# A change to a kernel

A Trainium2 kernel in raw Bass. Each change is traced through the code before it is run; then its result is given, and at the end why.

## The inputs

From the reference program:

~~~python
kernel_name = 'mk_decoder_preln_d4_seqx_r8_1f1ff6'
~~~

The reference program's inputs, by name, type and shape:

~~~text
x: float32 [8, 256, 128]
ctx_1024: float32 [8, 512, 128]
mask_BxSxS2_ik1: int32 [8, 256, 512]
mask_SxS2_ik0: int32 [256, 512]
L0_attn_wq: float32 [128, 1024]
L0_attn_wk_down: float32 [128, 64]
L0_attn_wv_down: float32 [128, 64]
L0_attn_wk_up: float32 [32, 128]
L0_attn_wv_up: float32 [32, 128]
L0_attn_wo: float32 [1024, 128]
L0_xattn_w_q: float32 [128, 128]
L0_xattn_w_k: float32 [128, 128]
L0_xattn_w_v: float32 [128, 128]
L0_xattn_w_o: float32 [128, 128]
L0_ffn_gate_w: float32 [16, 128]
L0_ffn_w1: float32 [16, 128, 512]
L0_ffn_w2: float32 [16, 512, 128]
L1_attn_Wq: float32 [8, 128, 16]
L1_attn_bq: float32 [8, 16]
L1_attn_Wk: float32 [8, 128, 16]
L1_attn_bk: float32 [8, 16]
L1_attn_Wv: float32 [8, 128, 16]
L1_attn_bv: float32 [8, 16]
L1_attn_Wc2q: float32 [8, 16, 8]
L1_attn_bc2q: float32 [8, 8]
L1_attn_Wo: float32 [128, 128]
L1_attn_bo: float32 [128]
L1_attn_g1: float32 [128]
L1_attn_beta1: float32 [128]
L1_attn_g2: float32 [128]
L1_attn_beta2: float32 [128]
L1_attn_W1: float32 [128, 512]
L1_attn_b1: float32 [512]
L1_attn_Wm: float32 [512, 8]
L1_attn_bm: float32 [8]
L1_attn_Wqo: float32 [8, 512]
L1_attn_bqo: float32 [512]
L1_attn_W2: float32 [512, 128]
L1_attn_b2: float32 [128]
L1_xattn_Wq: float32 [128, 128]
L1_xattn_bq: float32 [128]
L1_xattn_Wk: float32 [128, 128]
L1_xattn_bk: float32 [128]
L1_xattn_Wv: float32 [128, 128]
L1_xattn_bv: float32 [128]
L1_xattn_Wo: float32 [128, 128]
L1_xattn_bo: float32 [128]
L1_ffn_gate_query: float32 [16, 128]
L1_ffn_log_temp: float32 []
L1_ffn_w1: float32 [16, 128, 512]
L1_ffn_b1: float32 [16, 512]
L1_ffn_w2: float32 [16, 512, 128]
L1_ffn_b2: float32 [16, 128]
L2_attn_Wq: float32 [128, 1024]
L2_attn_Wkv: float32 [128, 512]
L2_attn_Wo: float32 [1024, 128]
L2_attn_bo: float32 [128]
L2_xattn_Wq: float32 [128, 128]
L2_xattn_bq: float32 [128]
L2_xattn_Wk: float32 [128, 128]
L2_xattn_bk: float32 [128]
L2_xattn_Wv: float32 [128, 128]
L2_xattn_bv: float32 [128]
L2_ffn_gate_w: float32 [8, 128]
L2_ffn_expert_gate: float32 [8, 352, 128]
L2_ffn_expert_up: float32 [8, 352, 128]
L2_ffn_expert_down: float32 [8, 128, 352]
L2_ffn_shared_gate: float32 [352, 128]
L2_ffn_shared_up: float32 [352, 128]
L2_ffn_shared_down: float32 [128, 352]
L3_attn_Wa: float32 [3072, 128]
L3_attn_Wout_w: float32 [128, 1024]
L3_attn_Wout_b: float32 [128]
L3_xattn_Wq: float32 [128, 128]
L3_xattn_bq: float32 [128]
L3_xattn_Wk: float32 [128, 128]
L3_xattn_bk: float32 [128]
L3_xattn_Wv: float32 [128, 128]
L3_xattn_bv: float32 [128]
L3_xattn_Wo: float32 [128, 128]
L3_xattn_bo: float32 [128]
L3_ffn_router_w: float32 [32, 128]
L3_ffn_router_b: float32 [32]
L3_ffn_weights1: float32 [32, 128, 32]
L3_ffn_bias1: float32 [32, 32]
L3_ffn_weights2: float32 [32, 32, 128]
L3_ffn_bias2: float32 [32, 128]
~~~

## The kernel

This version passes the check below. Parts that the changes do not touch are left out, as marked.

~~~python
import concourse.bass as bass
from concourse import mybir
from concourse.alu_op_type import AluOpType as ALU
from contextlib import ExitStack
import numpy as np
F32 = mybir.dt.float32
BF16 = mybir.dt.bfloat16
I32 = mybir.dt.int32
U32 = mybir.dt.uint32
ACT = mybir.ActivationFunctionType
AX = mybir.AxisListType.X
P = 128
B = 8
S = 256
QT = S // P
NT = B * QT
KX = 512
EPS = 1e-5
QUARTER = 4
MAX_ROW = 72
STACK = MAX_ROW + 3
M_LATER = 2
M1_AT = 1
RING = 8
BANK = 512
MASKED_FINITE = -1e9
MASKED = -1e30
class Step:
    def __init__(self, sem, per_pass):
        self.sem, self.per_pass = sem, per_pass
    def after(self, b, k):
        return b * self.per_pass + (k + 1)
def wait_step(eng, step, b, k):
    eng.wait_ge(step.sem, step.after(b, k))
class Semaphores:
    def __init__(self, nc, ctx, prefix):
        self.nc, self.ctx, self.prefix, self.used, self.steps = nc, ctx, prefix, [], []
    def __call__(self, name):
        self.used.append(self.ctx.enter_context(self.nc.semaphore(self.prefix + name)))
        return self.used[-1]
    def step(self, name, per_pass):
        self.steps.append(Step(self(name), per_pass))
        return self.steps[-1]
    def start(self, eng):
        for step in self.steps:
            eng.sem_inc(step.sem, 1)
# ... lines 47 to 56 left out
            def _(sp):
                for first, end in runs:
                    sp.sem_clear(range(first, end))
def attention(nc, x_sb, const, w, cfg):
# ... lines 61 to 84 left out
    with ExitStack() as ctx:
        sb = lambda n, s, d=F32: ctx.enter_context(nc.sbuf_tensor(cfg["name"] + n, s, d))
        ps = lambda n, s, d=F32: ctx.enter_context(nc.psum_tensor(cfg["name"] + n, s, d))
# ... lines 88 to 123 left out
        def source(par):
            return sources[:, par if small else 0, :] if cross else xT[:]
        if small:
# ... lines 127 to 129 left out
            q_dram = nc.dram_tensor(cfg["name"] + "q_dram", [5, P, S], BF16)
            k_dram = nc.dram_tensor(cfg["name"] + "k_dram", [3, P, nkeys], BF16)
            m_dram = nc.dram_tensor(cfg["name"] + "m_dram", [2, 3, H, S], BF16)
            one_rows = nc.dram_tensor(cfg["name"] + "one_rows", [H * nkeys], BF16)
# ... lines 134 to 145 left out
        if small:
            inverse = sb("inverse", [P, QT, H])
            heads_out = sb("heads_out", [P, QT, H, hd])
            headsT = sb("headsT", [P, S])
        else:
            sums = sb("sums", [P, 2, S])
# ... lines 152 to 163 left out
        if small:
            items += [("q8", 0, "act")]
        else:
            for c in range(nqc):
# ... lines 168 to 184 left out
        if small:
            items += [("norm", 0, "dve"), ("norm", 1, "dve"), ("headsT", 0, "act")]
        later = {"m": 2, "norm": 3, "headsT": 3}
        if small:
            later["v"] = 4
# ... lines 190 to 193 left out
        def item(kind, which=0):
            return [n for n, i in enumerate(items) if i[0] == kind][which]
        def made(eng, b, n):
            wait_step(eng, full[stage[n]], b, sum(stage[m] == stage[n] for m in range(n + 1)))
        def taken(eng, b, n):
            key = (items[n][2], stage[n])
            wait_step(eng, took[key], b, sum((items[m][2], stage[m]) == key for m in range(n + 1)))
        def took_sem(n):
            return took[items[n][2], stage[n]].sem
        src_loaded = sem.step("src_loaded", 16)
        ln_done = sem.step("ln_done", 3 * QT + 1)
        ln_pool = sem.step("ln_pool", 1)
        qm_done = sem.step("qm_done", H)
        if small:
            q_split = sem.step("q_split", 4)
            k_split = sem.step("k_split", 4)
            q_stored = sem.step("q_stored", 32)
            k_stored = sem.step("k_stored", 16)
            m_stored = [sem.step(f"m_stored_{j}_", 16) for j in range(halves)]
            m_stacked = [sem.step(f"m_stacked_{j}_", 16) for j in range(halves)]
            stacked = [sem.step(f"stacked_{j}_", 6 * 16) for j in range(H // QUARTER)]
        k_turned = sem.step("k_turned", 2 * nkc)
        v_added = sem.step("v_added", nkt)
        masks_in = sem.step("masks_in", 16)
        mask_steps = sem.step("mask_steps", 4 + QT)
        m_steps = sem.step("m_steps", 5 * halves)
        t_full = sem.step("t_full", units)
        exp_done = sem.step("exp_done", units)
        pv_done = sem.step("pv_done", groups)
        if small:
            inverted = sem.step("inverted", QT)
        else:
            sum_steps = sem.step("sum_steps", groups)
        ones_stored, ones_in = sem("ones_stored"), sem("ones_in")
        o_done = sem.step("o_done", groups)
        y_full = sem.step("y_full", 1)
        x_done = sem.step("x_done", QT * (2 if out_bias else 1))
        loads = [(w_q[:], w["w_q"]), (w_k[:], w["w_k"]), (w_v[:], w["w_v"]), (w_o[:], w["w_o"])]
        if rope:
            loads += [(w_qr[:], w["w_qr"]), (w_kr[:], w["w_kr"]), (cos_sin[:], w["cos_sin"])]
        if latent:
            loads += [(k_up[:], w["k_up"]), (v_up[:], w["v_up"])]
        if qk_bias:
            loads += [(b_q[:], w["b_q"]), (b_k[:], w["b_k"]), (b_v[:], w["b_v"].broadcast_to([P, P]))]
        if out_bias:
            loads += [(b_o[:], w["b_o"].broadcast_to([P, P]))]
        nloads = 16 * len(loads)
        mask_loaded = sem("mask_loaded")
        mask_made = sem("mask_made")
        def outputs(g, par):
            if small:
                return ps_o[:, 0, 1:2] if g == groups else ps_o[:, 0, g % 2:g % 2 + 1]
            return ps_o[:, (par * (groups + 1) + g) % 2]
        def two_back(eng, step, b):
            if not (isinstance(b, int) and b == 0):
                wait_step(eng, step, b - 1, 0)
        def order_by_parts():
            front = [("ln", 0), ("ln_rest", 0)]
            for n, it in enumerate(items):
                if it[0] == "m":
                    front.append(("negate", it[1]))
                front.append(("item", n))
            m_first = front.index(("item", item("m")))
            if halves == 2:
                front.remove(("item", item("m", 1)))
                front.insert(m_first + M_LATER, front.pop(m_first))
            rear, g, unread = [], 0, []
            for u in range(units + 4):
                if u < units:
                    rear.append(("scores", u))
                if u == 1:
                    rear.append(("project", 0))
                if u == 2:
                    rear.append(("add", 0))
                rear += [("outputs", k) for k in unread]
                unread = []
                while g < groups and last_unit(g) + 2 <= u:
                    rear.append(("values", g))
                    unread.append(g)
                    g += 1
            both = []
            for i, (kind, k) in enumerate(rear):
                both.append((kind, k, -1 if kind in ("project", "add") else 0))
                if halves == 2 and i == M1_AT:
                    both.append(("item", item("m", 1), 0))
                places = max(1, len(rear) * 9 // 10)
                both += [(f[0], f[1], 1) for j, f in enumerate(front) if min(j * places // len(front), len(rear) - 1) == i]
            return both
        def order_by_slots():
            after_scores = {0: [("negate", 1, 0), ("ln", 0, 2)], 3: [("outputs", 3, -1)], 7: [("outputs", 0, 0)],
                            8: [("negate", 0, 1)], 11: [("outputs", 1, 0)], 15: [("outputs", 2, 0)]}
            between = {1: [("item", item("m", 1), 0)], 2: [("values_second", 3, -1), ("item", item("q8"), 2)], 3: [("item", item("k"), 2)],
                       4: [("item", item("norm", 0), -1)], 5: [("item", item("norm", 1), -1)],
                       6: [("values_second", 0, 0), ("item", item("headsT"), -1)], 10: [("values_second", 1, 0)],
                       14: [("values_second", 2, 0)], 8: [("project", 0, -1)], 9: [("item", item("m", 0), 1)]}
            at_end = {0: [("ln_rest", 0, 2), ("stack", 3, 1)], 1: [("item", item("x"), 2), ("values_first", 3, -1)],
                      2: [("item", item("v"), 1)], 3: [("split", 0, 2)], 5: [("values_first", 0, 0)], 8: [("add", 0, -1)],
                      9: [("values_first", 1, 0)], 10: [("stack", 0, 2)], 11: [("stack", 1, 2)], 12: [("stack", 2, 2)],
                      13: [("values_first", 2, 0)]}
            first = {a: n for n, (kind, a, who) in enumerate(items) if kind == "s"}
            slots = []
            for u in range(units):
                slots.append(("scores", u, 0))
                slots += after_scores.get(u, [])
                slots.append(("item", first[u, 0], 1))
                slots += between.get(u, [])
                slots.append(("item", first[u, 1], 1))
                slots += at_end.get(u, [])
            return slots
        both = order_by_slots() if small else order_by_parts()
        furthest = 2 if small else 1
        rounds = (B - 1 - furthest) // 2
        order = [(k, off) for kind, k, off in both if kind == "item"]
        bank_of, before = {}, {}
        for pos, (n, off) in enumerate(order):
            bank_of[n] = pos % banks
            earlier = [q for q in range(pos) if q % banks == pos % banks]
            wrap = [q for q in range(len(order)) if q % banks == pos % banks]
            if earlier:
                before[n] = (order[earlier[-1]][0], off - order[earlier[-1]][1])
            else:
                before[n] = (order[wrap[-1]][0], off + 1 - order[wrap[-1]][1])
        def previous(n, b):
            last_n, back = before[n]
            steps = 0
            while isinstance(b, int) and not 0 <= b - back < B:
                last_n, back = before[last_n][0], back + before[last_n][1]
                steps += 1
                if steps > 2 * len(items):
                    return None, 0
            return last_n, back
        def passes(eng, emit):
            def straight(seq):
                for kind, k, off in both:
                    if 0 <= seq + off < B:
                        emit(kind, k, seq + off, (seq + off) % 2)
            if masked and small:
                for seq in range(-furthest, B + 1):
                    straight(seq)
                return
            for seq in range(-furthest, 1):
                straight(seq)
            with eng.Fori(0, rounds) as i:
                for c in (1, 2):
                    for kind, k, off in both:
                        emit(kind, k, i * 2 + (c + off), (c + off) % 2)
            for seq in range(2 * rounds + 1, B + 1):
                straight(seq)
        def split(eng, name, steps, b):
            x, r, part = whole[name], rest[name], parts[name]
            zero = const["zero"][:].broadcast_to(list(x.shape))
            eng.tensor_tensor(part[:, 0, :], x[:], zero, ALU.add).then_inc(steps.sem, 1)
            wait_step(eng, steps, b, 1)
            eng.tensor_tensor(r[:], x[:], part[:, 0, :], ALU.subtract).then_inc(steps.sem, 1)
            wait_step(eng, steps, b, 2)
            eng.tensor_tensor(part[:, 1, :], r[:], zero, ALU.add).then_inc(steps.sem, 1)
            wait_step(eng, steps, b, 3)
            eng.tensor_tensor(part[:, 2, :], r[:], part[:, 1, :], ALU.subtract).then_inc(steps.sem, 1)
        with nc.Block() as block:
            @block.sync
            def _(sp):
                sem.start(sp)
                for dst, s in loads:
                    sp.dma_start(dst, s).then_inc(weights, 16)
                if masked and not mask_each:
                    sp.dma_start(mask_in[:, 0, :], w["mask_q"]).then_inc(mask_loaded, 16)
                    sp.wait_ge(mask_made, 1)
                    sp.dma_start(mask_in[:, 0, :], w["mask_k"]).then_inc(mask_loaded, 16)
                if small:
                    sp.dma_start(one_rows[:].rearrange("(p k) -> p k", k=P), const["ones_bf"][0:H * nkeys // P, :]).then_inc(
                        ones_stored, 16)
                    sp.wait_ge(ones_stored, 16)
                    for par in range(2):
                        for i in range(3):
                            sp.dma_start(k_stack[MAX_ROW + i:MAX_ROW + i + 1, par].rearrange("a h k -> a (h k)"),
                                         one_rows[:].rearrange("(a k) -> a k", a=1)).then_inc(ones_in, 16)
                def step(kind, k, b, par):
                    if kind == "ln" and cross:
                        back = 2 if small else 1
                        if not (isinstance(b, int) and b < back):
                            taken(sp, b - back, item("v", -1))
                        sp.dma_start(source(par), w["ctxT"][bass.ds(b, 1)].rearrange("a p k -> p (a k)")).then_inc(
                            src_loaded.sem, 16)
                        if mask_each:
                            wait_step(sp, mask_steps, b, 0)
                            sp.dma_start(mask_in[:], w["masks"][bass.ds(b, 1)].rearrange("a p m k -> p (a m) k")).then_inc(
                                masks_in.sem, 16)
                    if kind == "split":
                        wait_step(sp, q_split, b, 4)
                        sp.dma_start(q_dram[0:3].rearrange("i p k -> p i k"), parts["q"][:]).then_inc(q_stored.sem, 16)
# ... lines 384 to 387 left out
                    if kind == "item" and small and items[k][0] == "m":
# ... lines 389 to 394 left out
                        sp.dma_start(q_stack[MAX_ROW:MAX_ROW + 3, par, heads], m_dram[half][:, heads]).then_inc(
                            m_stacked[half].sem, 16)
                    if kind == "stack":
                        heads = slice(QUARTER * k, QUARTER * (k + 1))
                        if not (isinstance(b, int) and b < 2):
# ... lines 400 to 413 left out
            def _(pool):
# ... lines 415 to 423 left out
                def step(kind, k, b, par):
                    if kind == "ln":
                        wait_step(pool, ln_done, b, QT * 2 + 1)
                        pool.tensor_tensor(rstd[:], mean_var[:, :, 1], const["minus_half"][:, 0:QT],
                                           ALU.pow).then_inc(ln_pool.sem, 1)
                    if kind == "split":
                        for quarter in stacked:
                            wait_step(pool, quarter, b, 0)
                        taken(pool, b, item("q8"))
                        split(pool, "q", q_split, b)
                        taken(pool, b, item("k"))
                        split(pool, "k", k_split, b)
                    if kind == "item" and rope and items[k][0] in "qk":
                        if k == 1:
# ... lines 438 to 447 left out
            def _(dve):
# ... lines 449 to 458 left out
                def step(kind, k, b, par):
                    if kind == "ln":
                        for t in range(QT):
                            dve.bn_stats(stats[:, t, :], x_sb[:, bass.ds(b * QT + t, 1), :]).then_inc(ln_done.sem, 1)
# ... lines 463 to 467 left out
                        dve.tensor_scalar(mean_var[:, :, 1], mean_var[:, :, 1], EPS, None, ALU.add).then_inc(ln_done.sem, 1)
                    if kind == "ln_rest":
                        wait_step(dve, ln_pool, b, 1)
                        wait_step(dve, full[stage[0]], b, 0)
# ... lines 472 to 488 left out
                    if kind == "item" and items[k][2] == "dve":
# ... lines 490 to 519 left out
                        elif kind == "m":
# ... lines 521 to 524 left out
                            dve.tensor_copy(m_rows[:, a, 0 if small else par, :], bank.bitcast(BF16)[:, 0:S]).then_inc(took_sem(n), 1)
                        elif kind == "norm":
                            blocks = bank.rearrange("p (h c) -> p h c", c=32)
                            dve.reciprocal(inverse[:, a, :], blocks[:, :, hd]).then_inc(inverted.sem, 1)
# ... lines 529 to 534 left out
                        else:
# ... lines 536 to 547 left out
                            else:
                                dve.tensor_reduce(mx[:, :, h], bank.rearrange("p (q k) -> p q k", q=QT), AX,
                                                  ALU.max).then_inc(took_sem(n), 1)
                    if kind == "negate":
                        half = k
                        hs = slice(H // halves * half, H // halves * (half + 1))
# ... lines 554 to 567 left out
                        dve.tensor_copy(mparts[:, :, 2, hs], mrest[:, 1, :, hs]).then_inc(m_steps.sem, 1)
                    if kind == "outputs" and not small:
                        g, o = k, outputs(k, par)
                        wait_step(dve, pv_done, b, g + 1)
                        dve.reciprocal(sums[:, g % 2, :], o[:, 1, :]).then_inc(sum_steps.sem, 1)
                        wait_step(dve, sum_steps, b, g + 1)
                        if g == 0:
                            wait_step(dve, y_full, b, 0)
                        dve.tensor_tensor(oT[:, g, :], o[:, 0, :], sums[:, g % 2, :], ALU.mult).then_inc(o_done.sem, 1)
                    if kind == "add":
                        wait_step(dve, y_full, b, 1)
                        for t in range(QT):
                            dve.tensor_tensor(x_sb[:, bass.ds(b * QT + t, 1), :], x_sb[:, bass.ds(b * QT + t, 1), :],
                                              outputs(groups, par)[:, 0, t * P:(t + 1) * P].rearrange("p (a k) -> p a k", a=1),
                                              ALU.add).then_inc(x_done.sem, 1)
                        if out_bias:
# ... lines 584 to 589 left out
            def _(act):
                act.wait_ge(ready, n_ready)
                act.wait_ge(weights, nloads)
                def step(kind, k, b, par):
                    if kind == "item" and items[k][2] == "act":
# ... lines 595 to 600 left out
                        elif kind == "some":
                            act.activation(some_row[:], bank[:, 0:S], ACT.Copy).then_inc(took_sem(n), 1)
                        elif kind == "headsT":
                            wait_step(act, y_full, b, 0)
                            act.activation(headsT[:], bank[:, 0:S], ACT.Copy).then_inc(took_sem(n), 1)
                        elif kind == "lat":
                            act.activation(lat[:], bank[0:64, :].rearrange("p (a s) -> p a s", a=2),
                                           ACT.Copy).then_inc(took_sem(n), 1)
                        elif kind == "q8":
                            wait_step(act, q_split, b, 0)
                            if qk_bias:
# ... lines 612 to 645 left out
                    if kind == "scores":
# ... lines 647 to 656 left out
                        act.activation(pr, pt, ACT.Exp, scale=scale).then_inc(exp_done.sem, 1)
                    if kind == "outputs" and small:
                        wait_step(act, pv_done, b, k + 1)
                        if k == 0:
                            wait_step(act, full[3], b, 0)
                        act.activation(oT[:, k, :], outputs(k, par)[:, 0, :], ACT.Copy).then_inc(o_done.sem, 1)
                passes(act, step)
            @block.tensor
            def _(pe):
# ... lines 666 to 669 left out
                def step(kind, k, b, par):
                    if kind == "item":
# ... lines 672 to 681 left out
                        elif kind == "some":
                            wait_step(pe, mask_steps, b, mask_steps.per_pass)
                            for t in range(QT):
                                last = pe.matmul(bank[:, t * P:(t + 1) * P], const["ones_bf"][:], some_diag[:, t, :],
                                                 start=True, stop=True)
                        elif kind == "norm":
                            wait_step(pe, o_done, b, groups)
                            for g in range(groups):
                                last = pe.transpose(bank[:, g * P:(g + 1) * P], oT[:, g, a * P:(a + 1) * P], const["ident"][:])
                        elif kind == "headsT":
                            taken(pe, b, item("norm", 1))
                            for t in range(QT):
                                last = pe.transpose(bank[:, t * P:(t + 1) * P], heads_out[:, t].rearrange("p h d -> p (h d)"),
                                                    const["ident"][:])
                        elif kind == "lat":
                            taken(pe, b, item("x"))
                            pe.matmul(bank[0:64, 0:S], w_k[:], xT[:], start=True, stop=True)
                            last = pe.matmul(bank[0:64, S:2 * S], w_v[:], xT[:], start=True, stop=True)
                        elif kind in ("q", "q8"):
                            taken(pe, b, item("x"))
                            a = a or 0
# ... lines 703 to 712 left out
                                last = pe.matmul(bank[:, 0:nkeys], w_k[:, a * P:(a + 1) * P], source(par), start=True, stop=True)
                                if rope:
                                    last = pe.matmul(bank[:, S:2 * S], w_kr[:, a * P:(a + 1) * P], source(par), start=True,
                                                     stop=True)
                        elif kind == "v":
                            width = min(BANK, vcols)
                            for j in range(BANK // width):
                                col = a * BANK + j * width
                                t, c0 = col // vcols, col % vcols
                                out = bank[:, j * width:(j + 1) * width]
                                if latent:
                                    last = pe.matmul(out, lat[:, 1, t * P:(t + 1) * P], v_up[:, c0:c0 + width], start=True,
                                                     stop=True)
                                else:
                                    last = pe.matmul(out, source(par)[:, t * P:(t + 1) * P], w_v[:, c0:c0 + width], start=True,
                                                     stop=True)
                        elif kind == "m":
                            wait_step(pe, m_steps, b, 5 * (a + 1))
                            for t in range(QT):
                                last = pe.transpose(bank.bitcast(BF16)[:, t * P:(t + 1) * P],
                                                    mparts[:, t, :, :].rearrange("p a h -> p (a h)"), const["ident_bf"][:])
                        else:
                            h, qt = a
                            if n == first_s:
                                late = [m for m in range(n) if items[m][2] == "act" and stage[m] == 1] if not small else []
                                if late:
                                    taken(pe, b, late[-1])
                                if rope:
                                    wait_step(pe, k_turned, b, 2 * nkc)
                                    wait_step(pe, qm_done, b, H)
                            if small and h % QUARTER == 0 and qt == 0:
                                wait_step(pe, stacked[h // QUARTER], b, 6 * 16)
                            queries = q_stack[0:MAX_ROW, par, h, :] if small else qm[:, par, h, :]
                            keys = k_stack[0:MAX_ROW, par, h, :] if small else kT[:, par, cfg["kchunk"](h), :]
                            for t in ([qt] if qt is not None else range(QT)):
                                seen_keys = P * (t + 1) if causal else nkeys
                                out = bank[:, 0:seen_keys] if qt is not None else bank[:, S * t:S * t + seen_keys]
                                last = pe.matmul(out, queries[:, t * P:(t + 1) * P], keys[:, 0:seen_keys], start=True,
                                                 stop=small or not masked)
                                if masked and not small:
                                    last = pe.matmul(out, const["ident_bf"][:], mask_q[:, t, :], start=False, stop=True)
                                if causal:
                                    last = pe.matmul(out[:, seen_keys - P:seen_keys], const["ident_bf"][:],
                                                     const["causal_q"][:], start=False, stop=True, skip_group_check=True)
                        last.then_inc(full[stage[n]].sem, 1)
                    if kind == "scores":
                        u = k
                        if u % (units // halves) == 0:
                            half = u // (units // halves)
                            if small and isinstance(b, int) and b == 0 and u == 0:
                                pe.wait_ge(ones_in, 6 * 16)
                            if small:
                                wait_step(pe, m_stacked[half], b, 16)
                            else:
                                taken(pe, b, item("m", half))
                        if u >= 2:
                            wait_step(pe, exp_done, b, u - 1)
                        else:
                            wait_step(pe, exp_done, b, 0)
                        for j in range(hpu):
                            h = u * hpu + j
                            for col, t, q0, nq in pieces:
                                out = ps_t[:, u % 2, j * hcols + col:j * hcols + col + nq]
                                queries = q_stack[0:STACK, par, h, :] if small else qm[:, par, h, :]
                                keys = k_stack[0:STACK, par, h, :] if small else kT[:, par, cfg["kchunk"](h), :]
                                last = pe.matmul(out, keys[:, t * P:(t + 1) * P], queries[:, q0:q0 + nq], start=True,
                                          stop=small and not masked)
                                diag = causal
                                if not small:
                                    last = pe.matmul(out, const["max_rows"][:, h, :], m_rows[:, half_of(h), par, q0:q0 + nq],
                                                     start=False, stop=not masked)
                                if masked:
                                    last = pe.matmul(out, const["ident_bf"][:], mask_k[:, par if mask_each else 0, t, q0:q0 + nq], start=False, stop=True)
                                if diag:
                                    last = pe.matmul(out[:, 0:P], const["ident_bf"][:], const["causal_k"][:], start=False,
                                                     stop=True, skip_group_check=True)
                        last.then_inc(t_full.sem, 1)
                    if kind in ("values", "values_first", "values_second"):
                        g = k
                        key_tiles = {"values": range(nkt), "values_first": (0, 1), "values_second": (2, 3)}[kind]
                        if kind != "values_second":
                            wait_step(pe, exp_done, b, last_unit(g) + 1)
                        if small and kind != "values_second":
                            if g == 1:
                                wait_step(pe, x_done, b, 0)
                            if g >= 1:
                                wait_step(pe, o_done, b, g)
                        elif not small and g == 1:
                            wait_step(pe, x_done, b, 0)
                        elif not small:
                            wait_step(pe, o_done, b, max(0, g - 1))
                        for i, (col, t, q0, nq) in enumerate(pieces):
                            if small and i not in key_tiles:
                                continue
                            for j in range(gh):
                                h = g * gh + j
                                u = h // hpu
                                c0 = (h % hpu) * hcols + col
                                prob = p_ring[:, u % RING, c0:c0 + nq]
                                if small:
                                    val, rows = v[:, par, t, h, :], slice(32 * j, 32 * j + 32)
                                else:
                                    hv = cfg["vhead"](h)
                                    val, rows = v[:, par, t, hv * hd:(hv + 1) * hd], slice(hd * j, hd * j + hd)
                                last = pe.matmul(outputs(g, par)[rows, 0, q0:q0 + nq], val, prob, start=(i == 0),
                                                 stop=(i == len(pieces) - 1), skip_group_check=True)
                        if not small:
                            for i, (col, t, q0, nq) in enumerate(pieces):
                                for j in range(gh):
                                    h = g * gh + j
                                    u = h // hpu
                                    c0 = (h % hpu) * hcols + col
                                    prob = p_ring[:, u % RING, c0:c0 + nq]
                                    last = pe.matmul(outputs(g, par)[hd * j:hd * j + hd, 1, q0:q0 + nq], const["ones"][:, 0:hd], prob,
                                                     start=(i == 0), stop=(i == len(pieces) - 1), skip_group_check=True)
                        if kind != "values_first":
                            last.then_inc(pv_done.sem, 1)
                    if kind == "project":
                        if small:
                            taken(pe, b, item("headsT"))
                            if isinstance(b, int) and b == B - 1:
                                wait_step(pe, o_done, b, groups)
                            else:
                                wait_step(pe, o_done, b + 1, 1)
                        else:
                            wait_step(pe, o_done, b, groups)
                        if groups == 1:
                            wait_step(pe, x_done, b, 0)
                        for t in range(QT):
                            if small:
                                last = pe.matmul(outputs(groups, par)[:, 0, t * P:(t + 1) * P], headsT[:, t * P:(t + 1) * P],
                                                 w_o[:, 0, :], start=True, stop=True)
                                continue
                            for g in range(groups):
                                last = pe.matmul(outputs(groups, par)[:, 0, t * P:(t + 1) * P], oT[:, g, t * P:(t + 1) * P],
                                                 w_o[:, g, :], start=(g == 0), stop=(g == groups - 1))
                        last.then_inc(y_full.sem, 1)
                passes(pe, step)
        sem.clear()
def normalize_all(nc, x_sb, xn, xT, const, name, to_dram=None):
    with ExitStack() as ctx:
        sb = lambda n, s, d=F32: ctx.enter_context(nc.sbuf_tensor(name + n, s, d))
        sem = Semaphores(nc, ctx, name)
        stats = sb("stats", [P, NT, 6])
        mean_var = sb("mean_var", [P, NT, 2])
        rstd = sb("rstd", [P, NT])
        if xT is not None:
            ps_x = ctx.enter_context(nc.psum_tensor(name + "ps_x", [P, 4, BANK], F32))
        stat_steps, powered, normed = sem("stat_steps"), sem("powered"), sem("normed")
        turned, copied, stored = sem("turned"), sem("copied"), sem("stored")
        with nc.Block() as block:
            @block.vector
            def _(dve):
                for t in range(NT):
                    dve.bn_stats(stats[:, t, :], x_sb[:, t, :]).then_inc(stat_steps, 1)
                for t in range(NT):
                    dve.wait_ge(stat_steps, t + 1)
                    dve.bn_aggr(mean_var[:, t, :], stats[:, t, :]).then_inc(stat_steps, 1)
                dve.wait_ge(stat_steps, 2 * NT)
                dve.tensor_scalar(mean_var[:, :, 1], mean_var[:, :, 1], EPS, None, ALU.add).then_inc(stat_steps, 1)
                dve.wait_ge(powered, 1)
                for t in range(NT):
                    dve.tensor_scalar(xn[:, t, :], x_sb[:, t, :], mean_var[:, t, 0:1], rstd[:, t:t + 1], ALU.subtract,
                                      ALU.mult).then_inc(normed, 1)
            @block.gpsimd
            def _(pool):
                pool.wait_ge(stat_steps, 2 * NT + 1)
                pool.tensor_tensor(rstd[:], mean_var[:, :, 1], const["minus_half"][:], ALU.pow).then_inc(powered, 1)
            @block.tensor
            def _(pe):
                for t in range(NT if xT is not None else 0):
                    pe.wait_ge(normed, t + 1)
                    pe.transpose(ps_x[:, t // 4, (t % 4) * P:(t % 4 + 1) * P], xn[:, t, :], const["ident"][:]).then_inc(
                        turned, 1)
            @block.scalar
            def _(act):
                for c in range(4 if xT is not None else 0):
                    act.wait_ge(turned, 4 * (c + 1))
                    act.activation(xT[:, c * BANK:(c + 1) * BANK], ps_x[:, c, :], ACT.Copy).then_inc(copied, 1)
            @block.sync
            def _(sp):
                sem.start(sp)
                if to_dram is not None:
                    for what, dst in to_dram:
                        if what == "xn":
                            sp.wait_ge(normed, NT)
                        s = xn if what == "xn" else x_sb
                        sp.dma_start(dst.rearrange("(t p) d -> p t d", p=P), s[:]).then_inc(stored, 16)
                    sp.wait_ge(stored, 16 * len(to_dram))
        sem.clear()
def ffn_argmax_experts(nc, x_sb, const, w, cfg):
    E, HID = 32, 32
    CH = E * HID // P
    EC = P // HID
    NB = NT * P // BANK
    TB = BANK // P
    with ExitStack() as ctx:
        sb = lambda n, s, d=F32: ctx.enter_context(nc.sbuf_tensor(cfg["name"] + n, s, d))
# ... lines 911 to 928 left out
        ps = ctx.enter_context(nc.psum_tensor(cfg["name"] + "ps", [P, 8, BANK], F32))
# ... lines 930 to 937 left out
        LOADED = 16 * len(loads)
        with nc.Block() as block:
            @block.sync
            def _(sp):
                sem.start(sp)
                for dst, s in loads:
                    sp.dma_start(dst, s).then_inc(loaded, 16)
            @block.gpsimd
            def _(pool):
                pool.memset(ohTb[:], 0.0)
                pool.memset(ohT[:], 0.0).then_inc(zeroed, 1)
# ... lines 949 to 1030 left out
def ffn_dense_experts(nc, x_sb, const, w, cfg):
    E, HID = 8, 352
    parts = [(0, P), (P, P), (2 * P, HID - 2 * P)]
    NB = NT * P // BANK
    TB = BANK // P
    U = E + 1
    with ExitStack() as ctx:
        sb = lambda n, s, d=F32: ctx.enter_context(nc.sbuf_tensor(cfg["name"] + n, s, d))
# ... lines 1039 to 1057 left out
        comb_dram = nc.dram_tensor(cfg["name"] + "comb_dram", (NT, E, P), F32, kind="Internal").ap()
        ps = ctx.enter_context(nc.psum_tensor(cfg["name"] + "ps", [P, 8, BANK], F32))
# ... lines 1060 to 1069 left out
        LOADED = 16 * len(loads)
# ... lines 1071 to 1088 left out
                def hidden_products(dve, blk, u):
                    for i, (c0, n) in enumerate(parts):
                        k = 3 * u + i
                        wait_step(dve, g_out, blk, k + 1)
                        wait_step(dve, u_full, blk, k + 1)
                        if i == 0:
                            wait_step(dve, y_full, blk, max(0, u - 1))
                        dve.tensor_tensor(hid[0:n, u % 2, i, :], gated[0:n, k % 2, :], ps[0:n, 2 + k % 2, :], ALU.mult).then_inc(
                            h_out.sem, 1)
                link = [0]
                def chain(ins):
                    link[0] += 1
                    ins.then_inc(route, 1)
                    dve.wait_ge(route, link[0])
                def spread(a):
                    return a.rearrange("p (t a) -> p t a", a=1).broadcast_to([P, NT, E])
# ... lines 1105 to 1172 left out
                def down(blk, u):
                    wait_step(pe, h_out, blk, 3 * u + 3)
                    if u == 0:
                        wait_step(pe, y_out, blk, 0)
                    for i, (c0, n) in enumerate(parts):
                        last = pe.matmul(ps[:, 6, :], w_d[0:n, u, i, :], hid[0:n, u % 2, i, :], start=(u == 0 and i == 0),
                                         stop=(u == U - 1 and i == 2))
                    last.then_inc(y_full.sem, 1)
# ... lines 1181 to 1202 left out
def ffn_capacity_experts(nc, x_sb, const, w, cfg):
    E, HID = 16, 512
    CAP = int(1.25 * NT * P / E)
    HC = HID // P
    PLACES = E * CAP
    HALF = CAP // 2
    PT = PLACES // P
    with ExitStack() as ctx:
        sb = lambda n, s, d=F32: ctx.enter_context(nc.sbuf_tensor(cfg["name"] + n, s, d))
# ... lines 1212 to 1231 left out
        slot_dram = nc.dram_tensor(cfg["name"] + "slot_dram", (PLACES, P), F32, kind="Internal").ap()
        y_dram = nc.dram_tensor(cfg["name"] + "y_dram", (PLACES, P), F32, kind="Internal").ap()
        ps = ctx.enter_context(nc.psum_tensor(cfg["name"] + "ps", [P, 8, BANK], F32))
# ... lines 1235 to 1280 left out
                def chain(ins):
                    link[0] += 1
                    ins.then_inc(route, 1)
                    dve.wait_ge(route, link[0])
                def spread(a):
                    return a.rearrange("p (t a) -> p t a", a=1).broadcast_to([P, NT, E])
                def by_expert(a):
                    return a.rearrange("p (a e) -> p a e", a=1).broadcast_to([P, NT, E])
# ... lines 1289 to 1383 left out
def ffn_choosing_experts(nc, x_sb, const, w, cfg):
    E, HID, CAP, ROUNDS = 16, 512, int(S * 2.0 / 16), 6
    HC = HID // P
    BQ = P // CAP
    J = B // BQ
    ROWS = J * P
    with ExitStack() as ctx:
        sb = lambda n, s, d=F32: ctx.enter_context(nc.sbuf_tensor(cfg["name"] + n, s, d))
# ... lines 1392 to 1394 left out
        xn_dram = nc.dram_tensor(cfg["name"] + "xn_dram", (NT * P, P), F32, kind="Internal").ap()
        sum_dram = nc.dram_tensor(cfg["name"] + "sum_dram", (NT * P, P), F32, kind="Internal").ap()
# ... lines 1397 to 1420 left out
        ps = ctx.enter_context(nc.psum_tensor(cfg["name"] + "ps", [P, 8, BANK], F32))
# ... lines 1422 to 1467 left out
                def spread(a):
                    return a.rearrange("p (t a) -> p t a", a=1).broadcast_to([P, QT * B, E])
# ... lines 1470 to 1601 left out
def attention_fidelity(nc, x_sb, y_all, const, w, name):
    H, HD, NQ = 8, 16, 8
    ratio, eps_cos = 0.5, 1e-8
    QROWS = H * NQ
    with ExitStack() as ctx:
        sb = lambda n, s, d=F32: ctx.enter_context(nc.sbuf_tensor(name + n, s, d))
# ... lines 1608 to 1634 left out
        ps = ctx.enter_context(nc.psum_tensor(name + "ps", [P, 8, BANK], F32))
# ... lines 1636 to 1646 left out
        p_out, o_full = sem.step("p_out", H), sem.step("o_full", 2)
        sum_steps, o_done = sem.step("sum_steps", 4), sem.step("o_done", 2)
        y_full, y_steps = sem.step("y_full", 1), sem.step("y_steps", 1 + QT)
        loads = [(w_q[:], w["w_q"]), (w_k[:], w["w_k"]), (w_v[:], w["w_v"]), (b_q[:], w["b_q"]), (b_k[:], w["b_k"]),
                 (b_v[:], w["b_v"].broadcast_to([P, P])), (w_c[:], w["w_c"]), (b_c[:], w["b_c"]),
                 (b_cr[:], w["b_cr"].broadcast_to([P, QROWS])), (w_o[:], w["w_o"]), (b_o[:], w["b_o"].broadcast_to([P, P]))]
        LOADED = 16 * len(loads)
        with nc.Block() as block:
            @block.sync
            def _(sp):
                sem.start(sp)
                for dst, s in loads:
                    sp.dma_start(dst, s).then_inc(loaded, 16)
# ... lines 1660 to 1680 left out
            def _(dve):
                dve.wait_ge(ready, 4)
                dve.wait_ge(loaded, LOADED)
                with dve.Fori(0, B) as b:
# ... lines 1685 to 1730 left out
                    def weights(h):
                        s = h % 2
                        wait_step(dve, sin_done, b, h + 1)
                        flat = lambda a: a.rearrange("p t k -> p (t k)")
                        dve.scalar_tensor_tensor(flat(fid[:, s]), flat(sine[:, s]), 0.1, flat(fid[:, s]), ALU.mult,
                                                 ALU.mult).then_inc(u_done.sem, 1)
                        wait_step(dve, u_done, b, h + 1)
                        wait_step(dve, mix_done, b, h + 1)
                        dve.tensor_tensor(z[:, h], fid[:, s], mixed[:, s], ALU.add).then_inc(z_done.sem, 1)
                        wait_step(dve, z_done, b, h + 1)
                        dve.tensor_reduce(mx[:, h, :], z[:, h], AX, ALU.max).then_inc(mx_done.sem, 1)
# ... lines 1742 to 1751 left out
                    for g in range(2):
# ... lines 1753 to 1757 left out
                        wait_step(dve, sum_steps, b, 2 * g + 2)
                        dve.tensor_tensor(oT[:, g, :], ps[:, 7 - g, 0:S], sums[:, g, :], ALU.mult).then_inc(o_done.sem, 1)
                    wait_step(dve, y_full, b, 1)
                    dve.tensor_tensor(attn[:], ps[:, 0, 0:S].rearrange("p (t d) -> p t d", t=QT), xn[:], ALU.add).then_inc(
# ... lines 1762 to 1793 left out
            def _(pe):
                pe.wait_ge(ready, 4)
                pe.wait_ge(loaded, LOADED)
                with pe.Fori(0, B) as b:
# ... lines 1798 to 1834 left out
                    def values(g):
                        wait_step(pe, p_out, b, 4 * g + 4)
                        for t in range(QT):
                            for j in range(4):
                                last = pe.matmul(ps[32 * j:32 * j + 32, 7 - g, 0:S], v[:, t, 4 * g + j, :], probT[:, 4 * g + j, t, :],
                                                 start=(t == 0), stop=(t == QT - 1), skip_group_check=True)
                        last.then_inc(o_full.sem, 1)
# ... lines 1842 to 1852 left out
                    values(1)
                    wait_step(pe, o_done, b, 2)
                    for t in range(QT):
                        for g in range(2):
# ... lines 1857 to 1860 left out
def fidelity_tail(nc, x_sb, y_all, const, w, name):
    FF, NQ = 512, 8
    FC, NB = FF // P, NT * P // BANK
    TB = BANK // P
    with ExitStack() as ctx:
        sb = lambda n, s, d=F32: ctx.enter_context(nc.sbuf_tensor(name + n, s, d))
# ... lines 1867 to 1882 left out
        ps = ctx.enter_context(nc.psum_tensor(name + "ps", [P, 8, BANK], F32))
# ... lines 1884 to 1891 left out
        LOADED = 16 * len(loads)
        ROUND = 1.5 * 2.0 ** 23
        with nc.Block() as block:
            @block.sync
            def _(sp):
                sem.start(sp)
                for dst, s in loads:
                    sp.dma_start(dst, s).then_inc(loaded, 16)
            @block.vector
            def _(dve):
                def row(i, n=NT):
                    return rows[:, i:i + 1, :].broadcast_to([P, n, P])
# ... lines 1904 to 1986 left out
            def _(dve):
                dve.tensor_tensor(n1[:], n1[:], rows[:, 2:3, :].broadcast_to([P, NT, P]), ALU.mult).then_inc(added, 1)
                dve.wait_ge(added, 1)
                dve.tensor_tensor(n1[:], n1[:], rows[:, 3:4, :].broadcast_to([P, NT, P]), ALU.add).then_inc(added, 1)
                dve.wait_ge(added, 2)
                dve.tensor_tensor(x_sb[:], x_sb[:], n1[:], ALU.add).then_inc(added, 1)
        sem.clear()
def attention_fidelity_layer(nc, x_sb, const, w, cfg):
    with nc.sbuf_tensor(cfg["name"] + "y_all", [P, NT, P], F32) as y_all:
        attention_fidelity(nc, x_sb, y_all, const, w, cfg["name"])
        fidelity_tail(nc, x_sb, y_all, const, w, cfg["name"] + "tail_")
def load_constants(nc, ctx, x_sb, x, const_in):
    const = {n: ctx.enter_context(nc.sbuf_tensor("const_" + n, list(a.shape), BF16 if n in BF16_CONSTS else F32))
             for n, a in const_in.items()}
    with ExitStack() as own:
        sem = Semaphores(nc, own, "start_")
        loaded, rounded = sem("loaded"), sem("rounded")
        wide = {n: own.enter_context(nc.sbuf_tensor("wide_" + n, list(const_in[n].shape), F32)) for n in BF16_CONSTS}
        with nc.Block() as block:
            @block.sync
            def _(sp):
                sp.dma_start(x_sb[:], x.rearrange("b (t p) d -> p (b t) d", p=P)).then_inc(loaded, 16)
                for n, a in const_in.items():
                    sp.dma_start(wide[n][:] if n in wide else const[n][:], a).then_inc(loaded, 16)
            @block.vector
            def _(dve):
                dve.wait_ge(loaded, 16 * (1 + len(const_in)))
                for n in BF16_CONSTS:
                    dve.tensor_copy(const[n][:], wide[n][:]).then_inc(rounded, 1)
        sem.clear()
    return const
def decoder(nc, x, out, const_in, layers):
    steps = {"L0f": ffn_capacity_experts, "L1f": ffn_choosing_experts, "L2f": ffn_dense_experts, "L3f": ffn_argmax_experts,
             "L1a": attention_fidelity_layer}
    with ExitStack() as ctx:
        x_sb = ctx.enter_context(nc.sbuf_tensor("x_sb", [P, NT, P], F32))
        const = load_constants(nc, ctx, x_sb, x, const_in)
        pool_dma = lambda n: ctx.enter_context(nc.semaphore(n))
# ... lines 2025 to 2029 left out
        with nc.semaphore("stored") as stored, nc.Block() as block:
            @block.sync
            def _(sp):
                sp.dma_start(out.rearrange("b (t p) d -> p (b t) d", p=P), x_sb[:]).then_inc(stored, 16)
                sp.wait_ge(stored, 16)
ORDER = ["L0a", "L0x", "L0f", "L1a", "L1x", "L1f", "L2a", "L2x", "L2f", "L3a", "L3x", "L3f"]
# ... lines 2036 to 2065 left out
def rope_table():
    d=64
    inv=(1.0/10000.0**(np.arange(0,d,2,dtype=np.float32)/d)).astype(np.float32)
    f=np.outer(np.arange(256,dtype=np.float32),inv).astype(np.float32)
    f=np.concatenate([f,f],1)
    cos,sin=np.cos(f).T.astype(np.float32),np.sin(f).T.astype(np.float32)
    sgn=np.where(np.arange(64)<32,-1,1).astype(np.float32)[:,None]
    t=np.stack([cos,sin*sgn],1)
    return np.concatenate([t,t],0)
BF16_CONSTS=('ident_bf','max_rows','causal_q','causal_k','expert_rows','before','ones_bf')
A=np.ascontiguousarray
def col(a): return A(np.reshape(a,(-1,1)))
def row(a): return A(np.reshape(a,(1,-1)))
def rows_o(wo_in_out,H,hd):
    if hd==8:
        return A(wo_in_out.reshape(128,1,128))
    return A(wo_in_out.reshape(-1,128,128).transpose(1,0,2))
def layouts(I):
    D={}
    W={}
# ... lines 2086 to 2090 left out
    T=lambda a:A(np.asarray(a).T)
# ... lines 2092 to 2115 left out
    D['L2x']={'w_q':np.asarray(I[p+'Wq']),'w_k':np.asarray(I[p+'Wk']),'w_v':np.asarray(I[p+'Wv']),'w_o':np.eye(128,dtype=np.float32).reshape(128,1,128),
          'b_q':col(I[p+'bq']),'b_k':col(I[p+'bk']),'b_v':row(I[p+'bv']),'masks':A(np.stack([mq,mk],2))}
    p='L3_ffn_'
    b2=np.zeros((128,128),np.float32); b2[:32]=I[p+'bias2']
# ... lines 2120 to 2138 left out
    D['L1a']={'w_q':hh(I[p+'Wq']),'w_k':hh(I[p+'Wk']),'w_v':hh(I[p+'Wv']),'b_q':col(I[p+'bq']),'b_k':col(I[p+'bk']),'b_v':row(I[p+'bv']),
      'w_c':A(wc.reshape(128,64)),'b_c':col(I[p+'bc2q']),'b_cr':row(I[p+'bc2q']),'w_o':A(wo.reshape(2,128,128).transpose(1,0,2)),'b_o':row(I[p+'bo']),
      'g1c':col(I[p+'g1']),'beta1c':col(I[p+'beta1']),'rows':A(np.stack([I[p+'g1'],I[p+'beta1'],I[p+'g2'],I[p+'beta2']])),
      'w_1':np.asarray(I[p+'W1']),'b_1':A(np.asarray(I[p+'b1']).reshape(4,128).T),'w_m':A(np.asarray(I[p+'Wm']).reshape(4,128,8).transpose(1,0,2)),
      'b_m':col(I[p+'bm']),'w_qo':np.asarray(I[p+'Wqo']),'b_qo':A(np.asarray(I[p+'bqo']).reshape(4,128).T),
# ... lines 2144 to 2148 left out
ATTENTIONS={
# ... lines 2150 to 2157 left out
def kernel(**inputs):
# ... lines 2159 to 2162 left out
    def dram(name, a):
        arrays[name] = np.ascontiguousarray(a)
        return nc.dram_tensor(name, arrays[name].shape, mybir.dt.from_np(arrays[name].dtype), kind="ExternalInput").ap()
# ... lines 2166 to 2173 left out
    out = nc.dram_tensor("out", (B, S, P), F32, kind="ExternalOutput").ap()
# ... lines 2175 to 2178 left out
~~~

## The check

Each version is built for the chip and then run in the instruction-level simulator with its race detector on. The run must end, and the outputs must be finite and agree with the reference within bounds. A version can fail by a data race, a semaphore race, a deadlock, NaN or inf, wrong values, a read of memory that it has not written, or a refusal by the build. The simulator fills memory that was never written with NaN and refuses most reads of bytes that still belong to an earlier tile.

## Change 1, to the kernel above

~~~diff
--- before.py
+++ after.py
@@ -280,16 +280,15 @@
                 both += [(f[0], f[1], 1) for j, f in enumerate(front) if min(j * places // len(front), len(rear) - 1) == i]
             return both
         def order_by_slots():
-            after_scores = {0: [("negate", 1, 0), ("ln", 0, 2)], 3: [("outputs", 3, -1)], 7: [("outputs", 0, 0)],
-                            8: [("negate", 0, 1)], 11: [("outputs", 1, 0)], 15: [("outputs", 2, 0)]}
-            between = {1: [("item", item("m", 1), 0)], 2: [("values_second", 3, -1), ("item", item("q8"), 2)], 3: [("item", item("k"), 2)],
-                       4: [("item", item("norm", 0), -1)], 5: [("item", item("norm", 1), -1)],
-                       6: [("values_second", 0, 0), ("item", item("headsT"), -1)], 10: [("values_second", 1, 0)],
-                       14: [("values_second", 2, 0)], 8: [("project", 0, -1)], 9: [("item", item("m", 0), 1)]}
-            at_end = {0: [("ln_rest", 0, 2), ("stack", 3, 1)], 1: [("item", item("x"), 2), ("values_first", 3, -1)],
-                      2: [("item", item("v"), 1)], 3: [("split", 0, 2)], 5: [("values_first", 0, 0)], 8: [("add", 0, -1)],
-                      9: [("values_first", 1, 0)], 10: [("stack", 0, 2)], 11: [("stack", 1, 2)], 12: [("stack", 2, 2)],
-                      13: [("values_first", 2, 0)]}
+            after_scores = {0: [("negate", 1, 0)], 1: [("ln", 0, 2)], 3: [("outputs", 3, -1)], 7: [("outputs", 0, 0)],
+                            8: [("negate", 0, 1)], 12: [("outputs", 1, 0)], 15: [("outputs", 2, 0)]}
+            between = {2: [("values_second", 3, -1)], 3: [("item", item("m", 1), 0)], 4: [("item", item("q8"), 2)],
+                       5: [("item", item("k"), 2)], 6: [("values_second", 0, 0), ("item", item("norm", 0), -1)],
+                       7: [("item", item("norm", 1), -1)], 8: [("item", item("headsT"), -1)], 9: [("project", 0, -1)],
+                       10: [("values_first", 1, 0)], 11: [("values_second", 1, 0)], 14: [("values_second", 2, 0)]}
+            at_end = {1: [("ln_rest", 0, 2), ("stack", 3, 1), ("values_first", 3, -1)], 2: [("item", item("x"), 2)],
+                      3: [("item", item("v"), 1)], 5: [("split", 0, 2), ("values_first", 0, 0)], 9: [("add", 0, -1)],
+                      10: [("item", item("m", 0), 1)], 11: [("stack", 0, 2)], 12: [("stack", 1, 2)], 13: [("stack", 2, 2), ("values_first", 2, 0)]}
             first = {a: n for n, (kind, a, who) in enumerate(items) if kind == "s"}
             slots = []
             for u in range(units):
@@ -795,8 +794,7 @@
                         if small and kind != "values_second":
                             if g == 1:
                                 wait_step(pe, x_done, b, 0)
-                            if g >= 1:
-                                wait_step(pe, o_done, b, g)
+                            wait_step(pe, o_done, b, g)
                         elif not small and g == 1:
                             wait_step(pe, x_done, b, 0)
                         elif not small:
~~~

### Trace

1. The diff, in order.
 - `after_scores`: `ln` moves from slot 0 to slot 1, and `outputs 1` moves from 11 to 12.
 - `between`: m1 1→3, q8 2→4, k 3→5, norm0 4→6, norm1 5→7, headsT 6→8, project 8→9, `values_second 1` 10→11. `values_first 1` goes from the end of 9 to inside 10, and m0 from inside 9 to the end of 10.
 - `at_end`: `ln_rest` and `stack 3` 0→1, x 1→2, v 2→3, split 3→5, add 8→9, stacks 0/1/2 from 10/11/12 to 11/12/13.
 - `values`: the `o_done` wait now also covers g=0.
 - Touched: the rotating item banks, the `ps_o` bank, `oT`, `headsT`, `p_ring`, `v`, `q_stack`, `k_stack`, `mparts`.

2. Completeness. Kinds old against new: negate 2, ln, ln_rest, outputs 4, values_first 4, values_second 4, x, q8, k, v, m 2, norm 2, headsT, project, add, split, stack 4. Each appears once with its old offset. With 32 `s` items the item order has 41 entries.

3. Count order inside one stage. `made` and `taken` count by item index, so issue order must follow it. norm0 (6), norm1 (7), headsT (8) all have offset -1: in order. m1(b) in slot 3 and m0(b+1) in slot 10 give m0(b), m1(b), m0(b+1): in order. x, q8, k come in slots 2, 4, 5, the same relative order. v has its own stage 4. The `s` order is unchanged. Counts stay right.

4. Item banks. `bank_of[n] = pos % banks` and `before` are recomputed from `order`. Taking banks=3 (the number is in an unseen line), headsT sits at position 24, bank 0; its predecessor is position 21, norm1, and its successor is position 27, s(9,1). For missing passes `previous` walks back. The reuse wait follows the new order, whichever number holds.

5. `ps_o`: four groups share one bank region through `g % 2`, and project uses half 1. Tensor order over iteration b is VF3(b-1) end of 1, VS3 2, VF0 end of 5, VS0 6, project(b-1) 9, VF1 10, VS1 11, VF2 end of 13, VS2 14. Could a start=True land between a first and its second half and clear the written bits of the quadrant? No start falls in any of the four intervals; VF1 stays behind project. The Trainium skill's page on PSUM makes this the condition, since `start` clears the whole bank in the written quadrants.

6. Reads of that bank against writes. VF3(b-1) waits `o_done` (b-1,3), hence outputs 2. VF0 now waits `o_done` (b,0), all four outputs of b-1; for b=0 the value is 0+1, met by `start`, and outputs 3(b-1) in slot 3 precedes slot 5. Project(b-1) waits `o_done, b + 1, 1` on its own index, hence outputs 0 of b. VF1 waits `x_done` (b,0), the add of b-1, and `o_done` (b,1). VF2 waits (b,2), outputs 1 in slot 12, before the end of slot 13. Every write to the bank has a wait that covers the last reader.

7. Does outputs 0 now hang? ScalarE in slot 7 runs `wait_step(act, full[3], b, 0)`, which needs headsT(b-1) on TensorE, now in slot 8, later than the outputs. TensorE must first pass s(7,0), norm1, s(7,1), scores 8 and s(8,0). Scores 8 waits `exp_done` (b,7), exps 0 to 6; exp 7 is already ahead of outputs 0 on ScalarE. Scores 8 also waits `m_stacked[1]`, fed by m1 in slot 3 through VectorE and sync. headsT needs norm1 taken by VectorE in slot 7. The items taken by ScalarE near there (q8 at 4, k at 5) come before outputs 0. None needs outputs 0, so TensorE reaches headsT, and ScalarE resumes.

8. Continuing that chain: ScalarE then does exp 8 and takes headsT in slot 8. Project in slot 9 needs headsT taken and outputs 0 done; both precede. Scores 9 needs exps 0 to 7, met before the stall. VectorE's add at the end of 9 waits `y_full`; s(9,1) before it is issued by TensorE after project. VF1 in slot 10 waits that add. No cycle. Last trip, seq=8: only offset -1 remains, and project(7) takes the `b == B - 1` branch, waiting all four outputs.

9. `oT`: norm reads the previous pass in slots 6 and 7 while outputs 0 of b wants `oT[:, 0]`. The same `full[3]` wait holds it until both norms and headsT are complete; outputs 1 follows on ScalarE. `headsT` is written after `y_full` (b,0).

10. `p_ring` has 8 slots. Units 0–3 are reused by exps 8–11, and VS0 is issued in 6. Units 4–7 are reused from exp 12, and VS1 is issued in 11, before scores 12. Units 8–11 are reused at next 0, VS2 in 14; units 12–15 at next 4, VS3 in 2. So the reuse wait can be met; its own line is left out. Even a wait at exp 11 for VS1 could be met, since TensorE reaches VS1 needing only eight exps.

11. `v[:, par]`: v(b+1) overwrites the parity of b-1, last read by VS3(b-1) in slot 2. v now comes at the end of 3, still behind it. The copy's guard is not printed, but the relative order is preserved.

12. `negate` and `m`: negate 1(b) in 0, m1(b) in 3, negate 0(b+1) in 8, m0(b+1) in 10, negate 1(b+1) at next 0. This is the old alternation on `mparts`. m1 is needed by scores 8, m0 by next scores 0. `m_stacked` waits stay.

13. Stacks. stack 3(b+1) at the end of 1 is ahead of s(12) in slot 12. Stacks 0, 1, 2 of b+2 overwrite parity b heads 0–11 after scores 0–11 have been issued; s(0) of that pass runs next iteration. Split on GpSimd waits every `stacked` at (b,0), whose newest is stack 3(b+1) from slot 1, ahead of split in 5. q8 on ScalarE in 4 waits `q_split` from the previous iteration's split. Sync order stays ln, stack 3, m1, split, m0, stacks.

14. First trips. seq=-2 emits ln, ln_rest, x, q8, k, split, stacks 0–2 in dependency order. seq=-1 emits stack 3(0), v(0), all `s`(0) and m0(0). seq=0 has m1(0) before scores 8. Source reload for b+2 waits v(b), taken one iteration earlier.

15. Weighing. The riskiest change is outputs 0 issued ahead of the headsT it waits for; steps 7 and 8 find no return dependency. The riskiest memory is the `ps_o` bank, closed by the `o_done` and `x_done` waits, with VF0's now explicit. Unprinted guards on `v`, `p_ring` and the stacks leave some doubt. The forecast is a pass; a hang would be the next most likely outcome.

Verdict before the run: it passes the check (chance of passing: 85 in 100).

### Result

The version passed the check. It also gave the right result on a Trainium2 chip.

## Why change 1 passed

A near version failed with a data race:

~~~text
PsumBankConflict: PSUM bank conflict (core 0): PE WRITE(L0x_ps_o) and the earlier Activation READ(L0x_ps_o) both use PSUM bank 7, partitions 0-31, and nothing orders them: the earlier instruction is Activation instruction #318 and engine PE is only synchronized with Activation instructions through #317.
Prior Instruction I-4324 : ACT Activation wait:S[L0x_pv_done]>=29 out=[dt.float32@L0x_oT_set+768:[[1024, 128], [1, 256]]] in=[dt.float32@L0x_ps_o_set+256:[[512, 128], [1, 256]], 0, 1, 0] func=ActivationFunctionType.Copy  update:S[L0x_o_done]++1
[cut]
~~~

From that version to this one:

~~~diff
--- before.py
+++ after.py
@@ -795,6 +795,5 @@
                             if g == 1:
                                 wait_step(pe, x_done, b, 0)
-                            if g >= 1:
-                                wait_step(pe, o_done, b, g)
+                            wait_step(pe, o_done, b, g)
                         elif not small and g == 1:
                             wait_step(pe, x_done, b, 0)
~~~

The weak point is `values_first 0`. It writes half 0 of the `ps_o` bank at the end of slot 5, two slots after ScalarE's `outputs 3` of the previous pass reads half 1 of the same bank.

In the old schedule `norm 0` stood in slot 4 with offset -1. Its `wait_step(pe, o_done, b, groups)` put TensorE behind all four outputs, so `if g >= 1:` did no harm. The change moves `norm 0` to slot 6, after both halves of `values 0`. `wait_step(pe, o_done, b, g)` now also runs for g=0 and asks for `outputs 3` of the pass before.

The near version lacks only that. Its message names an Activation read waiting for `pv_done` 29 = 6·4+5, from offset +256 into `oT` +768: `outputs 3` of b=6. The PE write is likely `values_first 0` of b=7. Without the new line its latest ScalarE wait covers exps 0 to 3. `outputs 3` is issued right after exp 3, which fits #318 against #317.

The deciding rule comes from the message and from the Trainium skill's page on PSUM: two engines may not use one bank and quadrant at once, even at different columns.

The trace in hindsight. The forecast was right. Step 6 decided it: `values_first 0` waits for all four outputs of the previous pass, and that wait can be met. It did not say that the old slot for `norm 0` had given this order, so the added wait reads there as a bonus rather than a necessity.

Step 10 is false in "TensorE reaches VS1 needing only eight exps": scores 11 waits `exp_done` at (b, 10), which is ten exps, 0 to 9. Exp 11 is still not among them, so its conclusion stands.

Step 4 assumed three banks. Steps 10, 11 and 13 leaned on guards that are left out. The pass settles the hang doubt of steps 7 and 8 and shows no fault from those guards in this schedule.

To carry over. When a schedule change moves an instruction later on its queue, list the waits it carried and check whether another instruction, now ahead of it, relied on them; for PSUM compare by bank and quadrant, not by columns.
